# Rebalancing of row-tile loads across the two hardware DMA queues, with earlier query-key matmuls and more clock-warming transposes on the tensor engine

A Trainium2 kernel in raw Bass, reviewed for correctness before it was run.

## The reference

~~~python
import numpy as np
import jax
import jax.numpy as jnp
def _softmax(x, axis=-1):
    return jax.nn.softmax(x, axis=axis)
def _gelu(x):
    return jax.nn.gelu(x, approximate=True)
def _silu(x):
    return jax.nn.silu(x)
def _sigmoid(x):
    return jax.nn.sigmoid(x)
def _layernorm(x, axis=-1, eps=1e-05):
    m = jnp.mean(x, axis=axis, keepdims=True)
    v = jnp.var(x, axis=axis, keepdims=True)
    return (x - m) / jnp.sqrt(v + eps)
def _scatter_add(tgt, idx, src, axis=0):
    return tgt.at[idx].add(src)
def _segment_sum(src, seg, n):
    return jax.ops.segment_sum(src, seg, n)
kernel_name = 'mk_flamingo_gated_d1_seqx_r8_929d22'
def setup_inputs(seed: int=0):
    np.random.seed(seed)
    _w = jnp.asarray
    def _rec_inputs():
        import jax
        import jax.numpy as jnp
        _rk = jax.random.key(seed)
        x = 0.0002417 + 0.9998 * jax.random.normal(jax.random.fold_in(_rk, 1), (8, 128, 128), jnp.float32)
        _lenS = 128 - jax.random.randint(jax.random.fold_in(_rk, 7), (8,), 0, max(1, 128 // 4) + 1, jnp.int32)
        _lenS2 = 128 - jax.random.randint(jax.random.fold_in(_rk, 8), (8,), 0, max(1, 128 // 4) + 1, jnp.int32)
        _ctx_1024P = jax.random.normal(jax.random.fold_in(_rk, 11), (8, 16, 128), jnp.float32)
        _ctx_1024c = jax.random.dirichlet(jax.random.fold_in(_rk, 511), 0.3 * jnp.ones((16,), jnp.float32), (8, 128))
        _ctx_1024t = jnp.einsum('bsk,bkd->bsd', _ctx_1024c, _ctx_1024P)
        _ctx_1024t = _ctx_1024t * jax.lax.rsqrt(jnp.mean(jnp.square(_ctx_1024t)) + 1e-12) * 0.953939
        ctx_1024 = 7.22013e-05 + 1.00017 * (_ctx_1024t + 0.3 * jax.random.normal(jax.random.fold_in(_rk, 611), (8, 128, 128), jnp.float32))
        _g = jax.random.normal(jax.random.fold_in(_rk, 9001), (2, 1), jnp.float32)
        _g = jnp.sign(_g) * jnp.maximum(jnp.abs(_g), 1.0) + (_g == 0) * 1.0
        g_xattn = _g[0]
        g_ffn = _g[1]
        return (x, ctx_1024, g_xattn, g_ffn)
    x, ctx_1024, g_xattn, g_ffn = _rec_inputs()
    def _L0_xattn_setup():
        import jax, jax.numpy as jnp
        import numpy as np
        D_MODEL = 128
        B, S = (4, 256)
        key = jax.random.key(seed)
        ks = jax.random.split(key, 10)
        s = 1.0 / np.sqrt(D_MODEL)
        return {'k': jax.random.normal(ks[0], (B, S, D_MODEL), jnp.float32), 'v': jax.random.normal(ks[1], (B, S, D_MODEL), jnp.float32), 'q': jax.random.normal(ks[2], (B, S, D_MODEL), jnp.float32), 'Wk': jax.random.normal(ks[3], (D_MODEL, D_MODEL), jnp.float32) * s, 'Wv': jax.random.normal(ks[4], (D_MODEL, D_MODEL), jnp.float32) * s, 'bv': jnp.zeros((D_MODEL,), jnp.float32), 'Wq': jax.random.normal(ks[5], (D_MODEL, D_MODEL), jnp.float32) * s, 'bq': jnp.zeros((D_MODEL,), jnp.float32), 'Wo': jax.random.normal(ks[6], (D_MODEL, D_MODEL), jnp.float32) * s, 'bo': jnp.zeros((D_MODEL,), jnp.float32)}
    _L0_xattn_all = _L0_xattn_setup()
    _L0_xattn_in = {k: v for k, v in _L0_xattn_all.items() if k in ('Wk', 'Wv', 'bv', 'Wq', 'bq', 'Wo', 'bo')}
    del _L0_xattn_all
    def _L0_ffn_setup():
        import jax, jax.numpy as jnp
        import numpy as np
        B, S, D = (4, 512, 128)
        H = 512
        RH = 128
        E = 16
        K = 2
        NS = 1
        def _swiglu(x, w1, w2, w3):
            return jax.nn.silu(x @ w1) * (x @ w2) @ w3
        key = jax.random.key(seed)
        ks = jax.random.split(key, 9)
        s = 0.02
        return {'x': jax.random.normal(ks[0], (B, S, D), dtype=jnp.float32), 'router_w': jax.random.normal(ks[1], (D, E), dtype=jnp.float32) * s, 'expert_bias': jnp.zeros((E,), dtype=jnp.float32), 'shared_w1': jax.random.normal(ks[2], (NS, D, H), dtype=jnp.float32) * s, 'shared_w2': jax.random.normal(ks[3], (NS, D, H), dtype=jnp.float32) * s, 'shared_w3': jax.random.normal(ks[4], (NS, H, D), dtype=jnp.float32) * s, 'routed_w1': jax.random.normal(ks[5], (E, D, RH), dtype=jnp.float32) * s, 'routed_w2': jax.random.normal(ks[6], (E, D, RH), dtype=jnp.float32) * s, 'routed_w3': jax.random.normal(ks[7], (E, RH, D), dtype=jnp.float32) * s}
    _L0_ffn_all = _L0_ffn_setup()
    _L0_ffn_in = {k: v for k, v in _L0_ffn_all.items() if k in ('router_w', 'expert_bias', 'shared_w1', 'shared_w2', 'shared_w3', 'routed_w1', 'routed_w2', 'routed_w3')}
    del _L0_ffn_all
    return {'x': x, 'ctx_1024': ctx_1024, 'g_xattn': g_xattn, 'g_ffn': g_ffn, 'L0_xattn_Wk': _L0_xattn_in['Wk'], 'L0_xattn_Wv': _L0_xattn_in['Wv'], 'L0_xattn_bv': _L0_xattn_in['bv'], 'L0_xattn_Wq': _L0_xattn_in['Wq'], 'L0_xattn_bq': _L0_xattn_in['bq'], 'L0_xattn_Wo': _L0_xattn_in['Wo'], 'L0_xattn_bo': _L0_xattn_in['bo'], 'L0_ffn_router_w': _L0_ffn_in['router_w'], 'L0_ffn_expert_bias': _L0_ffn_in['expert_bias'], 'L0_ffn_shared_w1': _L0_ffn_in['shared_w1'], 'L0_ffn_shared_w2': _L0_ffn_in['shared_w2'], 'L0_ffn_shared_w3': _L0_ffn_in['shared_w3'], 'L0_ffn_routed_w1': _L0_ffn_in['routed_w1'], 'L0_ffn_routed_w2': _L0_ffn_in['routed_w2'], 'L0_ffn_routed_w3': _L0_ffn_in['routed_w3']}
def reference(x, ctx_1024, g_xattn, g_ffn, L0_xattn_Wk, L0_xattn_Wv, L0_xattn_bv, L0_xattn_Wq, L0_xattn_bq, L0_xattn_Wo, L0_xattn_bo, L0_ffn_router_w, L0_ffn_expert_bias, L0_ffn_shared_w1, L0_ffn_shared_w2, L0_ffn_shared_w3, L0_ffn_routed_w1, L0_ffn_routed_w2, L0_ffn_routed_w3):
    import jax
    import jax.numpy as jnp
    def _L0_xattn_ref(k, v, q, Wk, Wv, bv, Wq, bq, Wo, bo):
        import jax, jax.numpy as jnp
        import numpy as np
        D_MODEL = 128
        B, S = (4, 256)
        kp = jnp.einsum('bsd,ed->bse', k, Wk)
        vp = jnp.einsum('bsd,ed->bse', v, Wv) + bv
        qp = jnp.einsum('bsd,ed->bse', q, Wq) + bq
        scale = 1.0 / jnp.sqrt(jnp.float32(kp.shape[-1]))
        scores = jnp.einsum('bqd,bkd->bqk', qp, kp) * scale
        probs = jax.nn.softmax(scores, axis=-1)
        ctx = jnp.einsum('bqk,bkd->bqd', probs, vp)
        return jnp.einsum('bqd,ed->bqe', ctx, Wo) + bo
    def _L0_ffn_ref(x, router_w, expert_bias, shared_w1, shared_w2, shared_w3, routed_w1, routed_w2, routed_w3):
        import jax, jax.numpy as jnp
        import numpy as np
        B, S, D = (4, 512, 128)
        H = 512
        RH = 128
        E = 16
        K = 2
        NS = 1
        def _swiglu(x, w1, w2, w3):
            return jax.nn.silu(x @ w1) * (x @ w2) @ w3
        shared_out = jnp.sum(jax.vmap(lambda w1, w2, w3: _swiglu(x, w1, w2, w3))(shared_w1, shared_w2, shared_w3), axis=0)
        scores = jax.nn.sigmoid(x @ router_w)
        sel_scores = scores + expert_bias
        _, top_idx = jax.lax.top_k(sel_scores, K)
        top_scores = jnp.take_along_axis(scores, top_idx, axis=-1)
        gates = jnp.sum(jax.nn.one_hot(top_idx, E, dtype=scores.dtype) * top_scores[..., None], axis=-2)
        xf = x.reshape(-1, D)
        gf = gates.reshape(-1, E).T
        def body(acc, ws):
            w1, w2, w3, g = ws
            return (acc + _swiglu(xf, w1, w2, w3) * g[:, None], None)
        routed_out, _ = jax.lax.scan(body, jnp.zeros_like(xf), (routed_w1, routed_w2, routed_w3, gf))
        return shared_out + routed_out.reshape(x.shape)
    x = x + jnp.tanh(g_xattn[0]) * _L0_xattn_ref(ctx_1024, ctx_1024, _layernorm(x, axis=-1), L0_xattn_Wk, L0_xattn_Wv, L0_xattn_bv, L0_xattn_Wq, L0_xattn_bq, L0_xattn_Wo, L0_xattn_bo)
    x = x + jnp.tanh(g_ffn[0]) * _L0_ffn_ref(_layernorm(x, axis=-1), L0_ffn_router_w, L0_ffn_expert_bias, L0_ffn_shared_w1, L0_ffn_shared_w2, L0_ffn_shared_w3, L0_ffn_routed_w1, L0_ffn_routed_w2, L0_ffn_routed_w3)
    return x
_drawn_inputs = setup_inputs
def setup_inputs(seed=0):
    import zlib
    import numpy as np
    out = dict(_drawn_inputs(seed))
    spreads = {'L0_xattn_bv': (0.0, 0.1),
     'L0_xattn_bq': (0.0, 0.385),
     'L0_xattn_bo': (0.0, 0.1),
     'L0_ffn_expert_bias': (0.0, 0.8)}
    factors = {'L0_ffn_router_w': 8.0,
     'L0_ffn_shared_w1': 5.588,
     'L0_ffn_shared_w2': 5.603,
     'L0_ffn_shared_w3': 5.583,
     'L0_ffn_routed_w1': 8.0,
     'L0_ffn_routed_w2': 8.0,
     'L0_ffn_routed_w3': 8.0}
    for name, (base, spread) in spreads.items():
        noise = np.random.default_rng([zlib.crc32(name.encode()), seed]).standard_normal(out[name].shape)
        drawn = base * np.exp(spread * noise) if base else spread * noise
        out[name] = jnp.asarray(drawn.astype(out[name].dtype))
    for name, factor in factors.items():
        out[name] = (out[name] * factor).astype(out[name].dtype)
    return out
~~~

## The kernel before

This version passed the check below.

Parts that the change does not touch are left out, as marked.

~~~python
from contextlib import ExitStack
import concourse.bass as bass
from concourse import mybir
F32 = mybir.dt.float32
BF16 = mybir.dt.bfloat16
I32 = mybir.dt.int32
U32 = mybir.dt.uint32
ALU = mybir.AluOpType
ACT = mybir.ActivationFunctionType
AX = mybir.AxisListType.X
P = 128
def flamingo_block(
    nc: bass.Bass,
    x: bass.AP,
    ctx_in: bass.AP,
    attn_params: bass.AP,
    row_params: bass.AP,
    shared_w: bass.AP,
    routed_w: bass.AP,
    out: bass.AP,
):
    B, S, D = x.shape
    E = routed_w.shape[0]
    H = shared_w.shape[1] // 3
    HJ = H // P
    HALF = B // 2
    SCALE = float(D) ** -0.5
    EPS = 1e-5
    BIG = 3.0e38
    TOP = 2
    TILES = TOP * B * S // P + E - 1
    ROUTE_CONSTS = 6
    ROUND = 1.5 * 2.0 ** (23 + P.bit_length() - 1)
    GROUP = 4
    GROUPS = -(-TILES // GROUP)
    SURE = TOP * B * S // P // GROUP
    PAIR = 2
    PAIRS = -(-TILES // PAIR)
    ROW = D + 1
    UP_RING = 4
    assert S == P and D == P and HALF * P == 512
    with ExitStack() as stack:
        def sb(name, shape, dt=F32):
            return stack.enter_context(nc.sbuf_tensor(name, shape, dt))
        def sem(name):
            return stack.enter_context(nc.semaphore(name))
        bank = [stack.enter_context(nc.psum_tensor(f"bank{i}", [P, 512], F32)) for i in range(8)]
# ... lines 48 to 112 left out
        picked_score = sb("picked_score", [P, TOP, B, E])
        gate_raw = sb("gate_raw", [P, TOP * B])
        gates = sb("gates", [P, TOP * B])
        silu_t = sb("silu_t", [P, 2, 512])
        hid = sb("hid", [P, HJ, 512])
        acc = sb("acc", [P, B, D])
        tile_w = sb("tile_w", [P, TILES, 3 * P])
        tile_x = sb("tile_x", [P, TILES, ROW])
        tile_place = sb("tile_place", [P, TILES], U32)
        tile_xT = sb("tile_xT", [P, 3, PAIR * P])
        tile_silu = sb("tile_silu", [P, 2, P])
        tile_hid = sb("tile_hid", [P, 3, P])
        tile_y = sb("tile_y", [P, TILES, D])
        picked_y = sb("picked_y", [P, TOP * B, D])
        gated = sb("gated", [P, B, D])
        part = sb("part", [P, B, D])
        final = sb("final", [P, B, D])
        sorted_x = nc.dram_tensor("sorted_x", [TILES * P, ROW], F32).ap()
        placed_y = nc.dram_tensor("placed_y", [TOP * B * S + TILES * P, D], F32).ap()
# ... lines 132 to 136 left out
        rows_zeroed = sem("rows_zeroed")
        rows_scattered = sem("rows_scattered")
        tile_x_loaded = [sem(f"tile_x_loaded{g}") for g in range(GROUPS)]
        tile_w_loaded = [sem(f"tile_w_loaded{j}") for j in range(TILES)]
        y_placed = sem("y_placed")
# ... lines 142 to 166 left out
        fused_done = sem("fused_done")
        fused_ready = sem("fused_ready")
        bias_ready = sem("bias_ready")
        vo_w_ready = sem("vo_w_ready")
# ... lines 171 to 177 left out
        xn_turned = sem("xn_turned")
        xnT_ready = sem("xnT_ready")
        xb_ready = sem("xb_ready")
        vo_done = sem("vo_done")
        vo_ready = sem("vo_ready")
        g_done = sem("g_done")
        g_ready = sem("g_ready")
        scores_done = sem("scores_done")
# ... lines 186 to 221 left out
        o_dram = out.rearrange("b s d -> s b d")
        def halves(h):
            return slice(h * HALF, (h + 1) * HALF)
        def tiles(g):
            return slice(GROUP * g, min(GROUP * (g + 1), TILES))
        def tiles_in_pair(p):
            return min(PAIR, TILES - PAIR * p)
        @block.sync
        def _(sp):
            for h in range(2):
                sp.dma_start(x_sb[:, halves(h), :], x_dram[:, halves(h), :]).then_inc(x_loaded[h], 16)
            sp.dma_start(ctx_sb[:, halves(1), :], c_dram[:, halves(1), :]).then_inc(ctx_loaded[1], 16)
            sp.dma_start(shared_sb[:, :], shared_w).then_inc(shared_loaded, 16)
            sp.wait_ge(padding_ready, 1)
            sp.dma_start(sorted_x.rearrange("(j p) d -> p j d", p=P), tile_x[:, :, :]).then_inc(rows_zeroed, 16)
            def load_weights(j):
                e = sp.value_load(tile_expert[0:1, j:j + 1], min_val=0, max_val=E - 1)
                sp.dma_start(tile_w[:, j, :], routed_w[bass.ds(e, 1), :, :].rearrange("e p f -> (e p) f"))\
                  .then_inc(tile_w_loaded[j], 16)
            def load_rows(g):
                sp.dma_start(tile_x[:, tiles(g), :], sorted_x.rearrange("(j p) d -> p j d", p=P)[:, tiles(g), :])\
                  .then_inc(tile_x_loaded[g], 16)
            def more_groups(g):
                if g < GROUPS:
                    with sp.If(count > GROUP * g):
                        if g + 1 < GROUPS:
                            load_rows(g + 1)
                        for j in range(tiles(g).start, tiles(g).stop):
                            load_weights(j)
                        more_groups(g + 1)
                    with sp.Else():
                        sp.wait_ge(y_placed, 16 * GROUP * g)
                else:
                    sp.wait_ge(y_placed, 16 * TILES)
            sp.wait_ge(tile_expert_ready, 2)
            for j in range(GROUP * SURE):
                load_weights(j)
            count = sp.value_load(tile_count[0:1, 0:1], min_val=GROUP * SURE, max_val=TILES)
            sp.wait_ge(rows_scattered, 16 * TOP * B)
            for g in range(SURE + 1):
                load_rows(g)
            more_groups(SURE)
            for q in range(B // 2):
                sp.dma_start(picked_y[:, 4 * q:4 * q + 4, :],
                             placed_y[0:TOP * B * S, :].rearrange("(n s) d -> s n d", s=S)[:, 4 * q:4 * q + 4, :])\
                  .then_inc(y_loaded[q], 16)
            for q in range(B // 2):
                sp.wait_ge(final_ready, q + 1)
                sp.dma_start(o_dram[:, 2 * q:2 * q + 2, :], final[:, 2 * q:2 * q + 2, :]).then_inc(stored, 16)
            sp.wait_ge(stored, 16 * (B // 2))
        @block.gpsimd
        def _(pool):
            pool.memset(ident[:, :], 0.0).then_inc(zeroed, 1)
            pool.wait_ge(zeroed, 1)
            pool.affine_select(out=ident[:, :], in_=ident[:, :], compare_op=ALU.not_equal, fill=1.0,
                               base=0, pattern=[[-1, P]], channel_multiplier=1).then_inc(ident_ready, 1)
            pool.memset(neg_half[:, :], -0.5).then_inc(consts_ready, 1)
            pool.memset(ones_mat[:, :], 1.0).then_inc(consts_ready, 1)
            pool.memset(ones_row[:, :], 1.0).then_inc(consts_ready, 1)
            pool.iota(x2n[:, :, :, D], pattern=[[S, TOP], [TOP * S, B]], base=0, channel_multiplier=1,
                      allow_small_or_imprecise_dtypes=True).then_inc(own_place_ready, 1)
            def inverse_deviation(n, h):
                pool.wait_ge(var_ready, 2 * n + h + 1)
                pool.tensor_tensor(rstd[:, n, halves(h)], var_eps[:, n, halves(h)], neg_half[:, :], ALU.pow)\
                    .then_inc(rstd_ready, 1)
            pool.wait_ge(consts_ready, 3)
            inverse_deviation(0, 0)
            inverse_deviation(0, 1)
            pool.memset(ones_bf[:, :], 1.0).then_inc(route_consts_ready, 1)
            pool.memset(half_less[:, :], 0.5 * (P - 1)).then_inc(route_consts_ready, 1)
            pool.iota(expert_index[:, :], pattern=[[1, E]], base=0, channel_multiplier=0,
                      allow_small_or_imprecise_dtypes=True).then_inc(route_consts_ready, 1)
            pool.iota(tile_start[:, :], pattern=[[P, TILES]], base=0, channel_multiplier=0,
                      allow_small_or_imprecise_dtypes=True).then_inc(route_consts_ready, 1)
            pool.memset(earlier_token[:, :], 1.0).then_inc(zeroed, 1)
            pool.memset(expert_order[:, :, :], 1.0).then_inc(zeroed, 1)
# ... lines 298 to 303 left out
            for h in range(2):
                pool.wait_ge(x_loaded[h], 16)
                pool.tensor_tensor(xb[:, halves(h), :], x_sb[:, halves(h), :],
                                   out_bias[:, None, :].to_broadcast([P, HALF, D]), ALU.add).then_inc(xb_ready, 1)
            pool.memset(tile_x[:, :, :], 0.0).then_inc(padding_cleared, 1)
            pool.wait_ge(padding_cleared, 1)
            pool.iota(tile_x[:, :, D], pattern=[[P, TILES]], base=TOP * B * S, channel_multiplier=1,
                      allow_small_or_imprecise_dtypes=True).then_inc(padding_ready, 1)
            inverse_deviation(1, 0)
            inverse_deviation(1, 1)
            pool.wait_ge(rows_zeroed, 16)
            pool.wait_ge(slot_ready, 1)
            pool.wait_ge(own_place_ready, 1)
            for k in range(TOP):
                for b in range(B):
                    if k == 0:
                        pool.wait_ge(x2n_ready, b + 1)
                    else:
                        pool.wait_ge(copies_ready, 1)
                    pool.indirect_dma_start(sorted_x[:, :], bass.IndirectOffsetOnAxis(slot[:, k * B + b:k * B + b + 1], 0),
                                            x2n[:, k, b, :], None).then_inc(rows_scattered, 16)
            pool.wait_ge(tile_expert_ready, 2)
            count = pool.value_load(tile_count[0:1, 0:1], min_val=GROUP * SURE, max_val=TILES)
            def group(g):
                pool.wait_ge(place_ready, g + 1)
                for j in range(tiles(g).start, tiles(g).stop):
                    pool.wait_ge(tile_y_ready, j + 1)
                    pool.indirect_dma_start(placed_y[:, :], bass.IndirectOffsetOnAxis(tile_place[:, j:j + 1], 0),
                                            tile_y[:, j, :], None).then_inc(y_placed, 16)
            def more_groups(g):
                if g < GROUPS:
                    with pool.If(count > GROUP * g):
                        group(g)
                        more_groups(g + 1)
            for g in range(SURE):
                group(g)
            more_groups(SURE)
        @block.scalar
        def _(act):
            act.dma_start(params[:, :], attn_params).then_inc(params_loaded, 16)
            act.dma_start(ctx_sb[:, halves(0), :], c_dram[:, halves(0), :]).then_inc(ctx_loaded[0], 16)
            act.dma_start(rows[:, :], row_params.to_broadcast([P, D + E + 2])).then_inc(rows_loaded, 16)
            nc.scalar.preload_act_table(ACT.Exp)
            act.wait_ge(wo_turned, 1)
            nc.scalar.copy(woT[:, :], bank[0][:, 0:128]).then_inc(woT_ready, 1)
            act.wait_ge(fused_done, 1)
            nc.scalar.copy(qk_w[:, :], bank[1][:, 0:128]).then_inc(fused_ready, 1)
            nc.scalar.copy(u_col[:, :], bank[1][:, 128:129]).then_inc(fused_ready, 1)
            act.wait_ge(rows_loaded, 16)
            nc.scalar.activation(tanh_g[:, :], gains, ACT.Tanh).then_inc(tanh_ready, 1)
            for h in range(2):
                act.wait_ge(ctx_turned, h + 1)
                nc.scalar.copy(ctxT[:, halves(h), :], bank[2 + h][:, :].rearrange("p (b s) -> p b s", b=HALF)).then_inc(ctxT_ready, 1)
            for h in range(2):
                act.wait_ge(xn_turned, h + 1)
                nc.scalar.copy(xnT[:, halves(h), :], bank[4 + h][:, :].rearrange("p (b s) -> p b s", b=HALF)).then_inc(xnT_ready, 1)
            act.wait_ge(fused_done, 2)
            nc.scalar.copy(vo_w[:, :], bank[6][:, 0:128]).then_inc(vo_w_ready, 1)
            act.wait_ge(tanh_ready, 1)
            nc.scalar.mul(out_bias[:, :], bank[6][:, 128:256], tanh_g[:, 0:1]).then_inc(bias_ready, 1)
            for h in range(2):
                act.wait_ge(neg_ready, h + 1)
                for b in range(HALF):
                    k = HALF * h + b
                    nc.scalar.activation(probs[:, k, :], bank[2 + h][:, b * S:(b + 1) * S], ACT.Exp,
                                         bias=neg_max[:, k:k + 1], scale=SCALE,
                                         accum_out=row_sum[:, k:k + 1]).then_inc(probs_ready, 1)
            nc.scalar.preload_act_table(ACT.Sigmoid)
            for h in range(2):
                act.wait_ge(x2_turned, h + 1)
                nc.scalar.copy(x2T[:, halves(h), :], bank[h][:, :].rearrange("p (b s) -> p b s", b=HALF)).then_inc(x2T_ready, 1)
            act.wait_ge(logits_ready, 1)
            nc.scalar.activation(scores[:, :, :], logits[:, :, :], ACT.Sigmoid).then_inc(sigmoid_ready, 1)
            act.wait_ge(shift_ready, 1)
            def normalise(b):
                nc.scalar.activation(x2n[:, 0, b, 0:D], x2[:, b, :], ACT.Identity, bias=shift[:, b:b + 1],
                                     scale=rstd[:, 1, b:b + 1]).then_inc(x2n_ready, 1)
            def copy_turned(h):
                act.wait_ge(x2n_turned, h + 1)
                nc.scalar.copy(x2nT[:, halves(h), :], bank[h][:, :].rearrange("p (b s) -> p b s", b=HALF)).then_inc(x2nT_ready, 1)
            for b in range(B):
                normalise(b)
                if b == B - 3:
                    copy_turned(0)
            nc.scalar.preload_act_table(ACT.Silu)
            for k in range(2 * HJ):
                act.wait_ge(up_done, k + 1)
                if k >= 2:
                    act.wait_ge(hid_ready, k - 1)
                nc.scalar.activation(silu_t[:, k % 2, :], bank[4 + 2 * (k % 2)][:, :], ACT.Silu).then_inc(silu_ready, 1)
                if k == 0:
                    copy_turned(1)
                    act.wait_ge(x2n_ready, B)
                    nc.scalar.copy(x2n[:, 1, :, 0:D], x2n[:, 0, :, 0:D]).then_inc(copies_ready, 1)
            act.wait_ge(tile_expert_ready, 2)
            count = act.value_load(tile_count[0:1, 0:1], min_val=GROUP * SURE, max_val=TILES)
            def turned(p):
                act.wait_ge(tile_turned, p + 1)
                n = P * tiles_in_pair(p)
                nc.scalar.copy(tile_xT[:, p % 3, 0:n], bank[2 + p % 2][:, 0:n]).then_inc(tile_xT_ready, 1)
            def group(g):
                for j in range(tiles(g).start, tiles(g).stop):
                    act.wait_ge(r_up_done, j + 1)
                    if j >= 2:
                        act.wait_ge(r_hid_ready, j - 1)
                    nc.scalar.activation(tile_silu[:, j % 2, :], bank[4 + j % UP_RING][:, 0:P], ACT.Silu).then_inc(r_silu_ready, 1)
                    if j % PAIR == 0 and j // PAIR + 1 < PAIRS:
                        turned(j // PAIR + 1)
            def more_groups(g):
                if g < GROUPS:
                    with act.If(count > GROUP * g):
                        group(g)
                        more_groups(g + 1)
            turned(0)
            for g in range(SURE):
                group(g)
            more_groups(SURE)
            act.wait_ge(gates_ready, 1)
            for b in range(B):
                act.wait_ge(y_loaded[b // 2], 16)
                nc.scalar.mul(gated[:, b, :], picked_y[:, TOP * b, :], gates[:, b:b + 1]).then_inc(gated_ready, 1)
        @block.vector
        def _(dve):
            def moments(n, src, h):
                for b in range(HALF):
                    k = HALF * h + b
                    nc.vector.bn_stats(stats[:, n, k, :], src[:, k, :]).then_inc(stats_ready, 1)
# ... lines 431 to 434 left out
                dve.wait_ge(moments_ready, B * n + HALF * (h + 1))
                nc.vector.tensor_scalar(var_eps[:, n, halves(h)], mean_var[:, n, halves(h), 1], EPS, None, ALU.add)\
                    .then_inc(var_ready, 1)
            def normalise(n, src, dst, h, ready):
# ... lines 439 to 455 left out
            for h in range(2):
                dve.wait_ge(g_done, h + 1)
                dve.wait_ge(fused_ready, 2)
                nc.vector.tensor_scalar(gT[:, halves(h), :], bank[h][:, :].rearrange("p (b s) -> p b s", b=HALF),
                                        u_col[:, 0:1], None, ALU.add).then_inc(g_ready, 1)
            for h in range(2):
                dve.wait_ge(scores_done, h + 1)
                nc.vector.reduce_max(row_max[:, halves(h)], bank[2 + h][:, :].rearrange("p (b s) -> p b s", b=HALF), AX)\
                    .then_inc(max_ready, 1)
                dve.wait_ge(max_ready, h + 1)
                nc.vector.tensor_scalar(neg_max[:, halves(h)], row_max[:, halves(h)], -SCALE, None, ALU.mult).then_inc(neg_ready, 1)
            for h in range(2):
                dve.wait_ge(vo_done, h + 1)
                nc.vector.tensor_copy(vo[:, halves(h), :], bank[6 + h][:, :].rearrange("p (b s) -> p b s", b=HALF)).then_inc(vo_ready, 1)
                dve.wait_ge(probs_ready, HALF * (h + 1))
                nc.vector.reciprocal(inv_sum[:, halves(h)], row_sum[:, halves(h)]).then_inc(inv_ready, 1)
                dve.wait_ge(tanh_ready, 1)
                dve.wait_ge(inv_ready, h + 1)
                nc.vector.tensor_scalar(coef[:, halves(h)], inv_sum[:, halves(h)], tanh_g[:, 0:1], None, ALU.mult).then_inc(coef_ready, 1)
                dve.wait_ge(probs_turned, h + 1)
                nc.vector.tensor_copy(probsT[:, halves(h), :], bank[4 + h][:, :].rearrange("p (b s) -> p b s", b=HALF)).then_inc(probsT_ready, 1)
            for h in range(2):
                dve.wait_ge(pv_done, h + 1)
# ... lines 479 to 507 left out
            dve.wait_ge(route_consts_ready, ROUTE_CONSTS)
            for k in range(TOP):
                last = nc.vector.tensor_tensor(onehot[:, k], expert_index[:, None, :].to_broadcast([P, B, E]),
                                               top_index[:, :, k:k + 1].to_broadcast([P, B, E]), ALU.is_equal)
# ... lines 512 to 519 left out
            def add_residual(t):
                dve.wait_ge(down_done, HJ * (t + 1))
                nc.vector.scalar_tensor_tensor(acc[:, halves(t), :], bank[t][:, :].rearrange("p (b s) -> p b s", b=HALF), tanh_g[:, 1:2],
                                               x2[:, halves(t), :], ALU.mult, ALU.add).then_inc(acc_ready, 1)
            def slots():
                dve.wait_ge(counts_done, 1)
                nc.vector.tensor_scalar(padded_count[:, :], bank[2][0:E, 128:256], ROUND, -ROUND, ALU.add, ALU.add)\
                    .then_inc(padded_ready, 1)
                dve.wait_ge(ranks_done, 1)
                step(nc.vector.tensor_tensor(picked_rank[:, :, :].rearrange("p (k b) e -> p k (b e)", k=TOP),
                                             onehot[:, :, :, :].rearrange("p k b e -> p k (b e)"),
                                             bank[3][:, None, 0:B * E].to_broadcast([P, TOP, B * E]), ALU.mult))
                with nc.allow_low_precision(reason="whole numbers below 2^24"):
                    nc.vector.reduce_sum(slot[:, :], picked_rank[:, :, :], AX).then_inc(slot_ready, 1)
# ... lines 534 to 540 left out
            def make_gates():
                step(nc.vector.tensor_tensor(picked_score[:, :, :, :].rearrange("p k b e -> p k (b e)"),
                                             onehot[:, :, :, :].rearrange("p k b e -> p k (b e)"),
                                             scores[:, :, :].rearrange("p b e -> p (b e)")[:, None, :].to_broadcast([P, TOP, B * E]), ALU.mult))
                step(nc.vector.reduce_sum(gate_raw[:, :], picked_score[:, :, :, :].rearrange("p k b e -> p (k b) e"), AX))
                nc.vector.tensor_scalar(gates[:, :], gate_raw[:, :], tanh_g[:, 1:2], None, ALU.mult).then_inc(gates_ready, 1)
# ... lines 547 to 554 left out
            dve.wait_ge(tile_expert_ready, 2)
            count = dve.value_load(tile_count[0:1, 0:1], min_val=GROUP * SURE, max_val=TILES)
            def evacuate(j):
                dve.wait_ge(r_down_done, j + 1)
                nc.vector.tensor_copy(tile_y[:, j, :], bank[j % 2][:, 0:D]).then_inc(tile_y_ready, 1)
            def group(g):
                dve.wait_ge(tile_x_loaded[g], 16)
                nc.vector.tensor_copy(tile_place[:, tiles(g)], tile_x[:, tiles(g), D]).then_inc(place_ready, 1)
                for j in range(tiles(g).start, tiles(g).stop):
                    dve.wait_ge(r_silu_ready, j + 1)
                    if j >= 3:
# ... lines 566 to 572 left out
            def more_groups(g):
                if g < GROUPS:
                    with dve.If(count > GROUP * g):
                        group(g)
                        more_groups(g + 1)
                    with dve.Else():
                        evacuate(GROUP * g - 2)
                        evacuate(GROUP * g - 1)
                else:
                    evacuate(TILES - 2)
                    evacuate(TILES - 1)
            for g in range(SURE):
                group(g)
            more_groups(SURE)
            dve.wait_ge(gates_ready, 1)
            dve.wait_ge(acc_ready, 2)
            for q in range(B // 2):
                dve.wait_ge(y_loaded[q], 16)
                for b in (2 * q, 2 * q + 1):
                    nc.vector.scalar_tensor_tensor(part[:, b, :], picked_y[:, TOP * b + 1, :], gates[:, B + b:B + b + 1], acc[:, b, :],
                                                   ALU.mult, ALU.add).then_inc(part_ready, 1)
                dve.wait_ge(part_ready, 2 * q + 2)
                dve.wait_ge(gated_ready, 2 * q + 2)
                nc.vector.tensor_tensor(final[:, 2 * q:2 * q + 2, :], gated[:, 2 * q:2 * q + 2, :], part[:, 2 * q:2 * q + 2, :], ALU.add)\
                    .then_inc(final_ready, 1)
        @block.tensor
        def _(pe):
            def keep_warm(n):
                for _ in range(n):
                    nc.tensor.transpose(bank[7][:, 0:P], ident[:, :], ident[:, :])
            pe.wait_ge(ident_ready, 1)
            keep_warm(7)
            pe.wait_ge(params_loaded, 16)
            nc.tensor.transpose(bank[0][:, 0:128], wo_sb, ident[:, :]).then_inc(wo_turned, 1)
            nc.tensor.matmul(bank[1][:, 0:128], wq_sb, wk_sb, start=True, stop=True)
            nc.tensor.matmul(bank[1][:, 128:129], wk_sb, bq_col, start=True, stop=True).then_inc(fused_done, 1)
            def turn(dst, src, h, done):
                for b in range(HALF):
                    last = nc.tensor.transpose(dst[:, b * P:(b + 1) * P], src[:, HALF * h + b, :], ident[:, :])
                last.then_inc(done, 1)
            for h in range(2):
                pe.wait_ge(ctx_loaded[h], 16)
                turn(bank[2 + h], ctx_sb, h, ctx_turned)
            for h in range(2):
                pe.wait_ge(xn_ready, HALF * (h + 1))
                turn(bank[4 + h], xn, h, xn_turned)
            nc.tensor.matmul(bank[7][:, 0:E], ones_mat[:, :], rw_sb, start=True, stop=True).then_inc(router_sum_done, 1)
            pe.wait_ge(woT_ready, 1)
            nc.tensor.matmul(bank[6][:, 0:128], wv_sb, woT[:, :], start=True, stop=True)
            pe.wait_ge(bv_ready, 1)
            pe.wait_ge(rows_loaded, 16)
            nc.tensor.matmul(bank[6][:, 128:256], bv_mat[:, :], woT[:, :], start=True, stop=False)
            nc.tensor.matmul(bank[6][:, 128:256], ones_row[:, :], bo_row, start=False, stop=True).then_inc(fused_done, 1)
            pe.wait_ge(fused_ready, 2)
            for h in range(2):
                pe.wait_ge(xnT_ready, h + 1)
                nc.tensor.matmul(bank[h][:, :], qk_w[:, :], xnT[:, halves(h), :], start=True, stop=True).then_inc(g_done, 1)
            for h in range(2):
                pe.wait_ge(g_ready, h + 1)
                for b in range(HALF):
                    k = HALF * h + b
                    last = nc.tensor.matmul(bank[2 + h][:, b * P:(b + 1) * P], gT[:, k, :], ctxT[:, k, :], start=True, stop=True)
                last.then_inc(scores_done, 1)
            pe.wait_ge(vo_w_ready, 1)
            pe.wait_ge(bias_ready, 1)
            pe.wait_ge(router_ready, 1)
            for h in range(2):
                pe.wait_ge(ctxT_ready, h + 1)
                for b in range(HALF):
                    last = nc.tensor.matmul(bank[6 + h][:, b * P:(b + 1) * P], ctxT[:, HALF * h + b, :], vo_w[:, :], start=True, stop=True)
                last.then_inc(vo_done, 1)
            for h in range(2):
                pe.wait_ge(probs_ready, HALF * (h + 1))
                turn(bank[4 + h], probs, h, probs_turned)
            for h in range(2):
                pe.wait_ge(probsT_ready, h + 1)
                pe.wait_ge(vo_ready, h + 1)
                for b in range(HALF):
                    k = HALF * h + b
                    last = nc.tensor.matmul(bank[6 + h][:, b * P:(b + 1) * P], probsT[:, k, :], vo[:, k, :], start=True, stop=True)
                last.then_inc(pv_done, 1)
            for h in range(2):
                pe.wait_ge(x2_ready, HALF * (h + 1))
                turn(bank[h], x2, h, x2_turned)
            for h in range(2):
                pe.wait_ge(x2T_ready, h + 1)
                for b in range(HALF):
                    k = HALF * h + b
                    last = nc.tensor.matmul(bank[2][:, k * E:(k + 1) * E], x2T[:, k, :], router_c[:, :], start=True, stop=True)
            last.then_inc(logits_done, 1)
            keep_warm(12)
            pe.wait_ge(x2n_ready, HALF)
            turn(bank[0], x2n[:, 0, :, 0:D], 0, x2n_turned)
            def count():
                pe.wait_ge(chosen_ready, 1)
                for b in range(B):
                    nc.tensor.matmul(bank[2][0:E, 128:256], chosen[:, b, :], ones_bf[:, :], start=(b == 0), stop=False)
                last = nc.tensor.matmul(bank[2][0:E, 128:256], half_less[:, :], ones_bf[0:1, :], start=False, stop=True)
                last.then_inc(counts_done, 1)
                nc.tensor.matmul(bank[3][:, 0:B * E], earlier_token[:, :], chosen[:, :, :], start=True, stop=False, skip_group_check=True)
                for b in range(B - 1):
                    nc.tensor.matmul(bank[3][:, (b + 1) * E:B * E], ones_bf[:, :],
                                     chosen[:, b:b + 1, :].to_broadcast([P, B - 1 - b, E]), start=False, stop=False,
                                     skip_group_check=True)
            def rank():
                pe.wait_ge(padded_ready, 1)
                nc.tensor.matmul(bank[3][:, 0:B * E].rearrange("p (b e) -> p b e", b=B), padded_count[:, :],
                                 expert_order[:, 0:1, :].to_broadcast([E, B, E]), start=False, stop=True, skip_group_check=True)
                nc.tensor.matmul(bank[2][:, 256:256 + 2 * E], padded_count[:, :], expert_order[:, :, :].rearrange("p a e -> p (a e)"),
                                 start=True, stop=True).then_inc(ranks_done, 1)
            count()
            rank()
            def share_up(k):
# ... lines 686 to 689 left out
                u = bank[5 + 2 * (k % 2)]
                xt = x2nT[:, halves(t), :]
                pe.wait_ge(x2nT_ready, t + 1)
                nc.tensor.matmul(a[:, :], w1s[:, j * P:(j + 1) * P], xt, start=True, stop=True)
                nc.tensor.matmul(u[:, :], w2s[:, j * P:(j + 1) * P], xt, start=True, stop=True).then_inc(up_done, 1)
            def share_down(k):
                t, j = k // HJ, k % HJ
                pe.wait_ge(hid_ready, k + 1)
                for b in range(HALF):
                    last = nc.tensor.matmul(bank[t][:, b * P:(b + 1) * P], hid[:, j, b * P:(b + 1) * P], w3s[:, j, :],
                                            start=(j == 0 and b == 0), stop=(j == HJ - 1), skip_group_check=True)
                last.then_inc(down_done, 1)
            pe.wait_ge(shared_loaded, 16)
# ... lines 703 to 711 left out
            pe.wait_ge(tile_expert_ready, 2)
            count = pe.value_load(tile_count[0:1, 0:1], min_val=GROUP * SURE, max_val=TILES)
            def turn_tiles(p):
                pe.wait_ge(tile_x_loaded[PAIR * p // GROUP], 16)
                if p >= 2:
                    pe.wait_ge(tile_xT_ready, p - 1)
                for i in range(tiles_in_pair(p)):
                    last = nc.tensor.transpose(bank[2 + p % 2][:, i * P:(i + 1) * P], tile_x[:, PAIR * p + i, 0:D], ident[:, :])
                last.then_inc(tile_turned, 1)
            def up(j):
# ... lines 722 to 726 left out
                dst = bank[4 + j % UP_RING]
                nc.tensor.matmul(dst[:, 0:P], tile_w[:, j, 0:P], xt, start=True, stop=True)
                nc.tensor.matmul(dst[:, P:2 * P], tile_w[:, j, P:2 * P], xt, start=True, stop=True).then_inc(r_up_done, 1)
            def down(j):
                pe.wait_ge(r_hid_ready, j + 1)
                if j >= 2:
                    pe.wait_ge(tile_y_ready, j - 1)
                nc.tensor.matmul(bank[j % 2][:, 0:D], tile_hid[:, j % 3, :], tile_w[:, j, 2 * P:3 * P], start=True, stop=True)\
                    .then_inc(r_down_done, 1)
            def group(g):
                for j in range(tiles(g).start, tiles(g).stop):
                    up(j)
                    if j % PAIR == 0 and j // PAIR + 1 < PAIRS:
                        turn_tiles(j // PAIR + 1)
                    if j == 1:
                        pe.wait_ge(acc_ready, 2)
                        down(0)
                    elif j > 2:
                        down(j - 2)
            def more_groups(g):
                if g < GROUPS:
                    with pe.If(count > GROUP * g):
                        group(g)
                        more_groups(g + 1)
                    with pe.Else():
                        down(GROUP * g - 2)
                        down(GROUP * g - 1)
                else:
                    down(TILES - 2)
                    down(TILES - 1)
            turn_tiles(0)
            for g in range(SURE):
                group(g)
            more_groups(SURE)
_INS = ['x', 'ctx_1024']
def kernel(**inputs):
    import numpy as _np
    import concourse.bacc as _bacc
    from concourse import mybir as _mybir
    from concourse.bass_utils import run_bass_kernel_spmd as _run
    nc = _bacc.Bacc("TRN2", target_bir_lowering=False, num_devices=1)
    arrays, args = {}, []
    for name in _INS:
        a = _np.ascontiguousarray(inputs[name])
        arrays[f"in_{name}_dram"] = a
        args.append(nc.dram_tensor(f"in_{name}_dram", a.shape, _mybir.dt.from_np(a.dtype), kind="ExternalInput").ap())
    w = {k.split("_", 1)[-1]: _np.asarray(v) for k, v in inputs.items()}
    s3 = w["ffn_shared_w3"][0]
    d = s3.shape[1]
    packed = {
        "attn_params": _np.concatenate([w["xattn_Wo"], w["xattn_Wq"], w["xattn_Wk"], w["xattn_Wv"], w["xattn_bq"][:, None],
                                        w["xattn_bv"][:, None], w["ffn_router_w"]], axis=1),
        "row_params": _np.concatenate([w["xattn_bo"], w["ffn_expert_bias"], _np.asarray(inputs["g_xattn"]),
                                       _np.asarray(inputs["g_ffn"])])[None, :],
        "shared_w": _np.concatenate([w["ffn_shared_w1"][0], w["ffn_shared_w2"][0],
                                     s3.reshape(-1, d, d).transpose(1, 0, 2).reshape(d, -1)], axis=1),
        "routed_w": _np.concatenate([w["ffn_routed_w1"], w["ffn_routed_w2"], w["ffn_routed_w3"]], axis=2),
    }
    for name, a in packed.items():
        arrays[f"in_{name}_dram"] = a
        args.append(nc.dram_tensor(f"in_{name}_dram", a.shape, _mybir.dt.from_np(a.dtype), kind="ExternalInput").ap())
    shape = inputs["x"].shape
    args.append(nc.dram_tensor("out_0_dram", shape, _mybir.dt.float32, kind="ExternalOutput").ap())
# ... lines 790 to 793 left out
~~~

## The change

The sync engine issues many routed-weight loads, so the loads of the sorted token rows move to the scalar engine's queue, where they start as soon as the scatter into `sorted_x` is complete. On the tensor engine the fused query-key product is issued as soon as `xnT` is ready, ahead of the router sum and the fused value-output weights, so the vector engine can start on `gT` earlier. Extra `keep_warm` transposes fill idle stretches at the start and before the routed experts, to keep the matmul clock up.

~~~diff
--- before.py
+++ after.py
@@ -256,11 +256,8 @@
             sp.wait_ge(tile_expert_ready, 2)
             for j in range(GROUP * SURE):
                 load_weights(j)
             count = sp.value_load(tile_count[0:1, 0:1], min_val=GROUP * SURE, max_val=TILES)
-            sp.wait_ge(rows_scattered, 16 * TOP * B)
-            for g in range(SURE + 1):
-                load_rows(g)
             more_groups(SURE)
             for q in range(B // 2):
                 sp.dma_start(picked_y[:, 4 * q:4 * q + 4, :],
                              placed_y[0:TOP * B * S, :].rearrange("(n s) d -> s n d", s=S)[:, 4 * q:4 * q + 4, :])\
@@ -396,8 +393,12 @@
                     act.wait_ge(x2n_ready, B)
                     nc.scalar.copy(x2n[:, 1, :, 0:D], x2n[:, 0, :, 0:D]).then_inc(copies_ready, 1)
             act.wait_ge(tile_expert_ready, 2)
             count = act.value_load(tile_count[0:1, 0:1], min_val=GROUP * SURE, max_val=TILES)
+            act.wait_ge(rows_scattered, 16 * TOP * B)
+            for g in range(SURE + 1):
+                act.dma_start(tile_x[:, tiles(g), :], sorted_x.rearrange("(j p) d -> p j d", p=P)[:, tiles(g), :])\
+                    .then_inc(tile_x_loaded[g], 16)
             def turned(p):
                 act.wait_ge(tile_turned, p + 1)
                 n = P * tiles_in_pair(p)
                 nc.scalar.copy(tile_xT[:, p % 3, 0:n], bank[2 + p % 2][:, 0:n]).then_inc(tile_xT_ready, 1)
@@ -600,9 +601,9 @@
             def keep_warm(n):
                 for _ in range(n):
                     nc.tensor.transpose(bank[7][:, 0:P], ident[:, :], ident[:, :])
             pe.wait_ge(ident_ready, 1)
-            keep_warm(7)
+            keep_warm(11)
             pe.wait_ge(params_loaded, 16)
             nc.tensor.transpose(bank[0][:, 0:128], wo_sb, ident[:, :]).then_inc(wo_turned, 1)
             nc.tensor.matmul(bank[1][:, 0:128], wq_sb, wk_sb, start=True, stop=True)
             nc.tensor.matmul(bank[1][:, 128:129], wk_sb, bq_col, start=True, stop=True).then_inc(fused_done, 1)
@@ -615,19 +616,19 @@
                 turn(bank[2 + h], ctx_sb, h, ctx_turned)
             for h in range(2):
                 pe.wait_ge(xn_ready, HALF * (h + 1))
                 turn(bank[4 + h], xn, h, xn_turned)
+            pe.wait_ge(fused_ready, 2)
+            for h in range(2):
+                pe.wait_ge(xnT_ready, h + 1)
+                nc.tensor.matmul(bank[h][:, :], qk_w[:, :], xnT[:, halves(h), :], start=True, stop=True).then_inc(g_done, 1)
             nc.tensor.matmul(bank[7][:, 0:E], ones_mat[:, :], rw_sb, start=True, stop=True).then_inc(router_sum_done, 1)
             pe.wait_ge(woT_ready, 1)
             nc.tensor.matmul(bank[6][:, 0:128], wv_sb, woT[:, :], start=True, stop=True)
             pe.wait_ge(bv_ready, 1)
             pe.wait_ge(rows_loaded, 16)
             nc.tensor.matmul(bank[6][:, 128:256], bv_mat[:, :], woT[:, :], start=True, stop=False)
             nc.tensor.matmul(bank[6][:, 128:256], ones_row[:, :], bo_row, start=False, stop=True).then_inc(fused_done, 1)
-            pe.wait_ge(fused_ready, 2)
-            for h in range(2):
-                pe.wait_ge(xnT_ready, h + 1)
-                nc.tensor.matmul(bank[h][:, :], qk_w[:, :], xnT[:, halves(h), :], start=True, stop=True).then_inc(g_done, 1)
             for h in range(2):
                 pe.wait_ge(g_ready, h + 1)
                 for b in range(HALF):
                     k = HALF * h + b
@@ -753,8 +754,9 @@
                         down(GROUP * g - 1)
                 else:
                     down(TILES - 2)
                     down(TILES - 1)
+            keep_warm(10)
             turn_tiles(0)
             for g in range(SURE):
                 group(g)
             more_groups(SURE)
~~~

## The check

The check is the build for the chip, then a run in the instruction-level simulator with its race detector on. The run must end, and the outputs must be finite and agree with the reference within bounds. The ways it can end:

A. it passes
B. a data race: two accesses to the same memory (SBUF, PSUM or DRAM) that nothing orders, a PSUM bank conflict among them
C. a semaphore race: a wait that different increments can meet, or an increment or clear that is not ordered with a wait and can change what the wait sees
D. deadlock or hang: instructions wait on each other for ever, whether the build finds the cycle, the simulator stops, or the run times out
E. NaN or inf turns up in an output or on the way
F. wrong values: finite, but they differ from the reference by more than the check allows
G. a read of memory that was never written or still holds another tile's data, or an access out of bounds
H. the build refuses the kernel: no space, an operand or instruction that the hardware rules do not allow, or a check of the builder such as low-precision accumulation
I. the chip stops the program with an error

## The review, before the run

The constants first. TILES = 16 + 15 = 31, GROUP = 4, GROUPS = 8 and SURE = 4. The scalar engine now loads groups 0 to 4. Groups 5 to 7 are still loaded by the sync engine, from `load_rows(g + 1)` inside `more_groups`.

**Sorted rows (DRAM) and `tile_x`: least trusted.**
- `sorted_x` is written by the zeroing DMA (`rows_zeroed`) and then by 16 indirect DMAs from gpsimd (`rows_scattered`, up to 256).
- The removed line `sp.wait_ge(rows_scattered, 16 * TOP * B)` guarded more than the five loads below it. It also stood ahead of `more_groups(SURE)`.
- The sync engine now waits for `tile_expert_ready`, issues 16 weight loads, reads `count` and enters `with sp.If(count > GROUP * g)` with g = 4. The first instruction there is `load_rows(5)`.
- Nothing on that path waits for `rows_scattered` or `rows_zeroed`. `tile_expert_ready` comes from the expert counts, which need neither DMA. The new `act.wait_ge(rows_scattered, ...)` holds only the scalar engine.
- The branch is taken unless every expert's token count is a multiple of 128, because any remainder pushes `count` above 16.
- `load_rows(5)` therefore reads rows 2560 to 3071 of `sorted_x` with no order against the scatter.
- It is also unordered against the zeroing DMA, which wrote those rows. Sharing the sync queue does not order the read of those rows after that write: the Trainium skill's "DMA: Bandwidth & Descriptors" says that a DMA that reads bytes an earlier DMA writes can see stale data even when both run on the same engine and queue.
- The window looks real. The scatters go one by one through software descriptor generation, and the k = 1 half also waits for `copies_ready`. The sync engine only has 16 short issues to get through.
- If `count` exceeds 20, group 5 is consumed. A stale load would then carry padding destinations, and some `placed_y` rows would never be written. If `count` is at most 20, the values stay right but the accesses are still unordered.

**Scalar-engine loads, groups 0 to 4.** These wait for all 256 increments. gpsimd waited for `rows_zeroed` before scattering, so both the source and `tile_x` are ordered. Each `tile_x_loaded[g]` still has exactly one DMA: 0 to 4 from scalar, 5 to 7 from sync.

**Deadlock over the new scalar wait.** The scatter needs `x2n_ready` and `copies_ready`. The scalar engine produces both before it reaches the wait, and all eight shared Silu calls come earlier too. No cycle.

**Earlier query-key matmuls.**
- They overwrite `bank[0]` and `bank[1]`. `bank[1]` is covered by `pe.wait_ge(fused_ready, 2)`.
- `bank[0]` was read by the `woT` copy, whose `woT_ready` wait now comes later. That copy precedes both `fused_ready` copies on the same in-order engine.
- The passing version already relied on such ordering: the scores matmul reuses `bank[2 + h]` and reads `ctxT` on the strength of the later `xnT_ready`.
- The scalar engine waits for `fused_done` 2 only after both `xnT` copies, so the new order closes no cycle. `fused_done` still counts 1 and then 2 in order.

**Router sum in `bank[7]`.** It is still followed by `pe.wait_ge(router_ready, 1)` before the value matmuls reuse that bank.

**`keep_warm(11)`.** It only writes `bank[7]` before any reader exists.

**`keep_warm(10)`.**
- `bank[7]` was last the `u` bank of shared step 7, read by the vector engine.
- `acc_ready` 2 needs all eight `down_done`, and no later code issues `share_down`. So `share_down(7)`, with its wait for `hid_ready` 8, has already run.
- `up(3)` next writes `bank[7]` on the same engine with `start=True`.

**Numerics, shapes, build.** The moved DMA has the same access patterns and dtype, and both queues are hardware-generated. Nothing new here.

Chances: A 6%, B 84%, C 1%, D 1%, E 1%, F 3%, G 3%, H 0.5%, I 0.5%.

Forecast: B.

## The result

The version failed with a data race.

~~~text
RaceCondition: Single-core race (core 0)
READ(sorted_x) without proper synchronization with prior op WRITE(sorted_x) that updates rows_zeroed to 16, but this READ only waited on rows_zeroed >= 0. Both are SDMA packets (numbered per (queue, engine) ring, over the whole run, in the order their producers registered them): prior is packets on HWDGE queue of SP (qSPDynamicHW) engines 0,1,2,3,4,5,6,7,8,9,10,11,12,13,14,15 (#4 on engine 0); current is packets on HWDGE queue of SP (qSPDynamicHW) engines 0,1,2,3,4,5,6,7,8,9,10,11,12,13,14,15 (#21 on engine 0): same ring (engine 0), but no packet from #4 up to (not including) #21 carries DMB,  [cut]
Prior Instruction I-57 :  SP DMACopy wait:S[padding_ready]>=1 out=[dt.float32@sorted_x_set:[[129, 128], [16512, 31], [1, 129]]] in=[dt.float32@tile_x_set:[[3999, 128], [129, 31], [1, 129]]] queue=qSPDynamicHW mode=Copy oob_is_err=True cce_op=AluOpType.bypass single_packet=False ant_dge_precooked=True  update:S[rows_zeroed]+=16
Current Instruction I-294 :  SP DMACopy out=[dt.float32@tile_x_set+2580:[[3999, 128], [129, 4], [1, 129]]] in=[dt.float32@sorted_x_set+330240:[[129, 128], [16512, 4], [1, 129]]] queue=qSPDynamicHW mode=Copy oob_is_err=True cce_op=AluOpType.bypass single_packet=False ant_dge_precooked=True  update:S[tile_x_loaded5]+=16
~~~

## The repair

A later version passed the same check. Against the failing version:

~~~diff
--- before.py
+++ after.py
@@ -251,18 +251,19 @@
                         more_groups(g + 1)
                     with sp.Else():
                         sp.wait_ge(y_placed, 16 * GROUP * g)
                 else:
                     sp.wait_ge(y_placed, 16 * TILES)
             sp.wait_ge(tile_expert_ready, 2)
             for j in range(GROUP * SURE):
                 load_weights(j)
             count = sp.value_load(tile_count[0:1, 0:1], min_val=GROUP * SURE, max_val=TILES)
+            sp.wait_ge(rows_scattered, 16 * TOP * B)
             more_groups(SURE)
             for q in range(B // 2):
                 sp.dma_start(picked_y[:, 4 * q:4 * q + 4, :],
                              placed_y[0:TOP * B * S, :].rearrange("(n s) d -> s n d", s=S)[:, 4 * q:4 * q + 4, :])\
                   .then_inc(y_loaded[q], 16)
             for q in range(B // 2):
                 sp.wait_ge(final_ready, q + 1)
                 sp.dma_start(o_dram[:, 2 * q:2 * q + 2, :], final[:, 2 * q:2 * q + 2, :]).then_inc(stored, 16)
             sp.wait_ge(stored, 16 * (B // 2))
~~~

## Why

The fault is a deleted wait that covered more code than the lines deleted with it. In the passing version, `sp.wait_ge(rows_scattered, 16 * TOP * B)` stood before the loop `for g in range(SURE + 1): load_rows(g)` and also before `more_groups(SURE)`. The change moved the wait and the loop to the scalar engine. It left `load_rows(g + 1)` inside `more_groups` on the sync engine.

With TILES = 31, GROUP = 4, GROUPS = 8 and SURE = 4, the scalar engine loads groups 0 to 4. The sync engine enters `more_groups(4)`, and when `count > 16` it first issues `load_rows(5)`. The message identifies this DMA:
- It updates `tile_x_loaded5`.
- The source offset 330240 is 2560 × 129, so it starts at row 2560, which is 5 × 4 × 128.
- The destination offset 2580 is 20 × 129, so it starts at tile 20.

The prior write, I-57, is the zeroing of `sorted_x`. It waits for `padding_ready` and raises `rows_zeroed`. The packet numbers agree with the code. On the sync queue, two `x` loads, one context load and the shared weights come before the zeroing, which makes it #4. Sixteen weight loads then take #5 to #20, and `load_rows(5)` is #21.

Between the two DMAs the sync engine waits only for `tile_expert_ready`. That semaphore depends on neither the zeroing nor the scatter. The read therefore saw `rows_zeroed >= 0`, that is, no wait at all. Both DMAs sit on the same ring, but the message says that no packet between them carries "DMB", so the ring does not order them either.

By the code, the same load is also unordered against the 16 scatters into `sorted_x`. The message does not name this pair.

The repair adds one line, `sp.wait_ge(rows_scattered, 16 * TOP * B)`, directly before `more_groups(SURE)`. The value 256 means that all 16 scatters have landed. gpsimd issues the first scatter only after `pool.wait_ge(rows_zeroed, 16)`, so the zeroing has also finished, both its write of `sorted_x` and its read of `tile_x`. One wait closes the reported pair and the unreported one. `load_rows(6)` and `load_rows(7)` come later on the same engine and are covered too.

This is a cure, since it orders the accesses themselves. A wait on `rows_zeroed` alone would have answered the printed message and left the load unordered against the scatters (not run).

The repair leaves the rest of the change in place, and that version passed. The loads on the scalar queue, `keep_warm(11)`, `keep_warm(10)` and the earlier query-key matmuls therefore had no part in the failure.

That I-294 registered packets implies the branch was taken, so `count` was above 16. The evidence does not settle whether `count` passed 20, in which case results of group 5 are used (at 17 to 20, `turn_tiles(10)` still transposes its first two tiles, but no `up` uses them), or whether any stale row was actually read. The result printed is the race alone, with no output comparison.

## On a chip

Yes, it could do harm: the Trainium skill's "DMA: Bandwidth & Descriptors" says that two DMAs on one queue are not ordered and that only a completion semaphore orders them. By the code, a load of group 5 that runs ahead of a scatter into its rows would bring padding rows and padding destinations for them, so with `count` above 20 some rows of `placed_y` would never be written. How often the timing would allow this was not measured.

## The review in hindsight

The review named the fault and its letter. The deciding step was to read the removed wait for everything behind it: "It also stood ahead of `more_groups(SURE)`". It then followed the sync engine to its first instruction in the branch, `load_rows(5)`, and asked which semaphores that path still waits on.

It placed the read at rows 2560 to 3071, which is where the tool's offset starts. It also refused to let the shared sync queue stand in for an order, which is the very point the message makes about the ring.

It put the scatter first and the zeroing DMA second, while the tool reported the zeroing. Both pairs lack an order by the code, so this is a matter of emphasis. Its clearances of the moved matmuls, the extra transposes and the scalar-engine loads agree with the later version, which kept them all and passed.

## What to carry to other kernels

When a wait moves to another engine together with the code it seems to guard, list every later instruction on the old engine that relied on it, including those inside helper functions and runtime branches. Each engine that still touches the buffer needs its own wait or a chain of semaphores to one. Being on the same DMA queue is no substitute when the later DMA reads what the earlier one wrote. Look for the wait at the end of the chain, and check that each link waits for the one before it: here `rows_scattered` at 256 also implies that the zeroing has finished, because gpsimd waits for `rows_zeroed` before its first scatter.
